# A change to a kernel

A Trainium2 kernel in Tile. Each change is traced through the code before it is run; then its result is given, and at the end why.

## The inputs

From the reference program:

~~~python
kernel_name = 'mk_cond_seq_d4_seqx_r2_1ec00c'
~~~

The reference program's inputs, by name, type and shape:

~~~text
x: float32 [8, 512, 512]
condB_dt: float32 [8]
itok_B_34_63: int32 [8]
fside_Bx16xSxS_0: float32 [8, 16, 512, 512]
itok_B_0_7: int32 [8]
condB_safetyscore: float32 [8]
mask_Bx1xSxS_bk0: bool [8, 1, 512, 512]
L0_cond_A_grid: float32 [2, 512, 512]
L0_cond_B_grid: float32 [3, 512, 512]
L1_cond_W_ada: float32 [512, 1024]
L1_cond_b_ada: float32 [1024]
L1_cond_Wq: float32 [512, 512]
L1_cond_bq: float32 [512]
L1_cond_Wk: float32 [512, 512]
L1_cond_bk: float32 [512]
L1_cond_Wv: float32 [512, 512]
L1_cond_bv: float32 [512]
L1_cond_Wo: float32 [512, 512]
L1_cond_bo: float32 [512]
L1_cond_W1: float32 [512, 2048]
L1_cond_b1: float32 [2048]
L1_cond_W2: float32 [2048, 512]
L1_cond_b2: float32 [512]
L1_cond_g2: float32 [512]
L1_cond_beta2: float32 [512]
L2_cond_Wi: float32 [8, 512, 2048]
L2_cond_bi: float32 [8, 2048]
L2_cond_Wo: float32 [8, 2048, 512]
L2_cond_bo: float32 [8, 512]
L2_cond_gamma: float32 [8, 512]
L2_cond_beta: float32 [8, 512]
L3_cond_U: float32 [512, 32]
L3_cond_V: float32 [512, 32]
L3_cond_safety_bias: float32 [512]
L3_cond_gate_w1: float32 [128, 512]
L3_cond_gate_b1: float32 [128]
L3_cond_gate_w2: float32 [1, 128]
L3_cond_gate_b2: float32 [1]
L3_cond_resp_w: float32 [512, 32]
L3_cond_resp_b: float32 [512]
~~~

## The kernel

This version passes the check below. Parts that the changes do not touch are left out, as marked.

~~~python
import math
from contextlib import ExitStack
import numpy as np
import concourse.bass as bass
import concourse.tile as tile
from concourse import mybir
from concourse.masks import make_identity
from concourse._compat import with_exitstack
F32 = mybir.dt.float32
BF16 = mybir.dt.bfloat16
I32 = mybir.dt.int32
U8 = mybir.dt.uint8
# ... lines 13 to 15 left out
PSUM = bass.MemoryType.PSUM
NB = 8
S = 512
D = 512
P = 128
R = 4
# ... lines 22 to 25 left out
KC = D // P
RK = 32
# ... lines 28 to 33 left out
def fused_kernel(ctx: ExitStack, tc: tile.TileContext, a: dict):
    nc = tc.nc
    const = ctx.enter_context(tc.tile_pool(name="const", bufs=1))
    small = ctx.enter_context(tc.tile_pool(name="small", bufs=4))
    xp = ctx.enter_context(tc.tile_pool(name="xp", bufs=1))
# ... lines 39 to 49 left out
        return xp.tile([P, R, D], F32, name=f"x{b}", tag=f"x{b % 4}", bufs=1)
    xt = {0: x_home(0)}
    wo8 = ctx.enter_context(tc.tile_pool(name="w8", bufs=1))
# ... lines 53 to 58 left out
    def layernorm(dst, src, eps, tag, pin=lambda i: i):
# ... lines 60 to 73 left out
        xp.tile([P, KC, D], F32, name=f"wada{h}", tag=f"x{2 + h}", bufs=1) for h in range(2)
# ... lines 75 to 157 left out
    io = ctx.enter_context(tc.tile_pool(name="io", bufs=1, reuse_waits="tile"))
    g2 = const.tile([P, 2, KC], F32, name="g2")
# ... lines 160 to 163 left out
    wl3 = const.tile([P, KC, RK], F32, name="wl3")
# ... lines 165 to 170 left out
def w8(pool, name):
    return pool.tile([P, KC, D], F32, name=name, tag="w8", bufs=4)
# ... lines 173 to 179 left out
):
    nc = tc.nc
    pin = tc.keep_in_program_order
# ... lines 183 to 186 left out
    def mm(out, lhsT, rhs, start, stop):
        pin(nc.tensor.matmul(out, lhsT=lhsT, rhs=rhs, start=start, stop=stop))
    with ExitStack() as ctx:
        cp = ctx.enter_context(tc.tile_pool(name="coef", bufs=1))
        gp = ctx.enter_context(tc.tile_pool(name="edge", bufs=1))
        ps = ctx.enter_context(tc.tile_pool(name="l0_ps", bufs=1, space=PSUM))
# ... lines 193 to 210 left out
        def rows_in(t, src, r=slice(0, R)):
            nc.sync.dma_start(t[:, r, :], src.rearrange("(p r) j -> p r j", r=R)[:, r, :])
        with tc.tile_pool(name="raw", bufs=1) as rp:
# ... lines 214 to 230 left out
            halves = slice(0, 2), slice(2, 4)
# ... lines 232 to 268 left out
        def add(rows, side=0, sign=0, first=False, last=False):
            for r in (0, 3, 1, 2):
                o = r + side
                turn = 1 + o // R if o in (-1, R) else 1
                mm(acc[r], zi[:, sign, turn : turn + P], rows(o % R), first, last)
# ... lines 274 to 310 left out
        tt(d, q[:, :, 1:513:511], q[:, :, 2:512:509], ALU.subtract)
# ... lines 312 to 317 left out
        ):
            coefs[m] = dram.tile([S + 2 * o, D], F32, name=f"coef_{m}")
            pin(
                nc.gpsimd.dma_start(
                    coefs[m][o : o + S, :].rearrange("(p r) j -> p r j", r=R), w
# ... lines 323 to 326 left out
            if m in "qg":
                pin(nc.gpsimd.dma_start(coefs[m][S + 1 : S + 2, :], w[P - 1 : P, R - 1, :]))
        gab = const.tile([P, R, 2, 4], F32, name="gab")
        tab = small.tile([P, R, 4], F32, name="tab", tag="tab", bufs=1)
        for i, (u, v, o) in enumerate(((ca, cb, 0), (cb, ca, 508))):
            for k, c in enumerate((u, v)):
# ... lines 333 to 340 left out
        for i, (o, w) in enumerate(((0, (-3.0, 3.0, -1.0)), (509, (1.0, -3.0, 3.0)))):
            for k in range(3):
                for dst, src in (
                    (gte[:, 1 : R + 1, i, k : k + 1], b2[:, :, o + k : o + k + 1]),
                    (gte[:, 0 : R + 2 : R + 1, i, k : k + 1], hgs[:, :, i, k : k + 1]),
                ):
                    pin(nc.gpsimd.tensor_scalar_mul(dst, src, w[k]))
        t = wp.tile([P, R, D], F32, name="t")
        tt(t, q[:, :, 2:514], q[:, :, 0:512], ALU.subtract)
# ... lines 350 to 357 left out
        tt(sgn, s2[:, 0:1], s2[:, 1:2], ALU.subtract)
# ... lines 359 to 371 left out
        for p, i in ends:
            u = [(0, 1, 2, 3), (W + 1, W, W - 1, W - 2)][i]
            v = [qe[p, :, c : c + 1] for c in u]
            tt(d[p], v[1], v[2], ALU.subtract)
            stt(v[0], d[p], 3.0, v[3], ALU.mult, ALU.add)
        te = gp.tile([N, 3, W], F32, name="te")
        tt(te, qe[:, :, 2 : W + 2], qe[:, :, 0:W], ALU.subtract)
# ... lines 379 to 386 left out
        stt(se, se, sgn, rr[:, 3, :], ALU.mult, ALU.subtract)
# ... lines 388 to 391 left out
        tt(ab[:, 1, :], ec[:, 11, :], ec[:, 10, :], ALU.subtract)
        tt(ab, ab, fe[:, 0:1, :].to_broadcast([N, 2, W + 2]), ALU.mult)
        g8 = gp.tile([N, 2, 4], F32, name="g8")
        for p, i in ends:
            cols = (slice(1, 5), slice(W - 3, W + 1))[i]
            for k in range(2):
                o = 8 * i + 4 * k
                tt(g8[p, k, :], ab[p, (k, 1 - k)[i], cols], gw[p, o : o + 4], ALU.mult)
# ... lines 400 to 403 left out
        tt(se, se, ab[:, 0, C], ALU.subtract)
        tt(se, se, ab[:, 1, C], ALU.subtract)
# ... lines 406 to 408 left out
        pe = embed(ps)
# ... lines 410 to 430 left out
        for i, k in enumerate(blocks):
# ... lines 432 to 442 left out
        for r in range(R):
            pin(
                nc.vector.tensor_scalar(
                    x[:, r, :], x[:, r, :], mv[:, r, 0:1], rs[:, r : r + 1], ALU.subtract, ALU.mult
# ... lines 447 to 450 left out
def attention_stage(
    tc, a, small, xp, xt, x_home, x1d, grid, ident, sc1, shift, io, wo8, w, rows,
    g2, mhalf, load_w, load_late,
):
    nc = tc.nc
    with ExitStack() as ctx:
        wp = ctx.enter_context(tc.tile_pool(name="aw", bufs=1, reuse_waits="tile"))
        pp = ctx.enter_context(tc.tile_pool(name="ap", bufs=2, reuse_waits="tile"))
        ps = ctx.enter_context(tc.tile_pool(name="a_ps", bufs=1, space=PSUM, reuse_waits="tile"))
        pin = tc.keep_in_program_order
        def mm(out, lhsT, rhs, start, stop):
            pin(nc.tensor.matmul(out, lhsT=lhsT, rhs=rhs, start=start, stop=stop))
        def tp(out, src):
            pin(nc.tensor.transpose(out, src, ident))
        bqk, bvc, bo = rows
        bvr = io.tile([P, KC, P], F32, name="bvr", tag="v0", bufs=2)
        def add_bv():
            pb = ps.tile([P, D], F32, name="pb", tag="m")
# ... lines 469 to 475 stand in the diff
            mask[b, r] = mu
        def mask_out(b, r):
            m = pp.tile([P, S], BF16, name=f"mk_{b}_{r}", tag=f"mk{r}", bufs=1)
            pin(nc.scalar.activation(m, mask[b, r], AF.Copy, scale=NEG))
            mask[b, r] = m
        def load_mask(b, r):
            mask_in(b, r)
            mask_out(b, r)
        def x1_in(b, c):
            tag, bufs = ("tr", 2) if b or c < 2 else (f"s{c}", 1)
# ... lines 486 to 492 stand in the diff
                pin(nc.scalar.activation(tv, trv, AF.Identity, bias=h, scale=g))
            else:
                pin(nc.vector.tensor_scalar(tv, trv, g, h, ALU.mult, ALU.add))
            x1s[b, c] = t
        def x1_back(b, r):
            tr = ps.tile([P, KC, P], F32, name=f"xb_{b}_{r}", tag="tr", bufs=2)
            for c in range(KC):
                tp(tr[:, c, :], x1s[b, c][:, r::R])
            pin(
                nc.vector.tensor_tensor(
                    xt[b][:, r, :], tr.rearrange("p c f -> p (c f)"), bo, ALU.add
                )
            )
        def block(out, lhsT, rhs):
            def half(h):
                for k in (2 * h, 2 * h + 1):
                    mm(out, lhsT(k), rhs(k), k == 0, k == KC - 1)
            return half
        def q_block(b, c, tag="m"):
            pr = ps.tile([P, S], F32, name=f"pq_{b}_{c}", tag=tag)
            half = block(
                pr, lambda k: w["Wq"][:, k, c * P : (c + 1) * P], lambda k: x1s[b, k]
# ... lines 515 to 517 left out
            t = pp.tile([P, S], F32, name=f"qt_{b}_{c}", tag="qt")
# ... lines 519 to 524 left out
            qs[b, c] = t
        def k_block(b, c, tag="m", turn=None):
            pr = ps.tile([P, S], F32, name=f"pk_{b}_{c}", tag=tag)
            for k in range(KC):
                mm(
                    pr, w["Wk"][:, k, c * P : (c + 1) * P], x1s[b, k], k == 0, k == KC - 1
                )
                if k == 1 or k == (2 if turn else 3):
                    yield
                if turn and k == 2:
                    turn(0)
                    turn(1)
            t = pp.tile([P, S], F32, name=f"kt_{b}_{c}", tag="kt")
            pin(nc.scalar.activation(t, pr, AF.Identity, bias=bqk[:, 1, c : c + 1]))
            ks[b, c] = t
            if turn:
                turn(2)
                turn(3)
        def v_block(b, m, tag="m", bufs=1):
            pr = ps.tile([P, D], F32, name=f"pv_{b}_{m}", tag=tag, bufs=bufs)
            half = block(
                pr,
                lambda k: x1s[b, k][:, m * P : (m + 1) * P],
# ... lines 548 to 551 left out
            t = io.tile([P, D], F32, name=f"v_{b}_{m}", tag=f"v{m}", bufs=2)
            pin(nc.scalar.copy(t, pr))
            vs[b, m] = t
        def o_block(b, r, tag="m"):
            o = ps.tile([P, D], F32, name=f"o_{b}_{r}", tag=tag)
            half = block(
                o, lambda k: cts[b, k][:, r * P : (r + 1) * P], lambda k: w["Wo"][:, k, :]
# ... lines 559 to 564 left out
        def gv(out, x, y, op):
            pin(nc.vector.tensor_tensor(out, x, y, op))
            gs["last"] = out[:, 0, 0:1] if len(out.shape) == 3 else out[:, 0:1]
        def coef(n, key, p):
# ... lines 569 to 574 left out
            if key == "g":
                rows = rows[2 : S + 2, :]
            elif key == "q" and p == 2:
                rows, o = rows[2 : S + 2, :], 2
            else:
                rows = rows[0:S, :]
# ... lines 581 to 603 left out
        def grid_gate(i):
            t = gs.pop("last", None)
# ... lines 606 to 608 left out
        def grid_ghosts(n):
# ... lines 610 to 624 left out
            gv(e1, e1, e2[:, 0:R, :], ALU.subtract)
            gs[n, "ghost"] = e1
        def grid_op(n, op):
# ... lines 628 to 638 left out
            elif key == "w":
                t = gs[n, "q", p]
                gv(t, gs[n, "q", p + 1], t, ALU.subtract)
            elif key in "CG":
                gv(e, e, gs.pop((n, key.lower(), p)), ALU.add)
            elif key == "+":
                gv(e[:, :, L], e[:, :, L], gs[n, "q", p][:, :, M], ALU.add)
            elif key == "-":
                gv(e[:, :, M], e[:, :, M], gs.pop((n, "q", p))[:, :, L], ALU.subtract)
            elif key == "A":
                gv(e[:, :, M], e[:, :, M], gs.pop((n, "a", p))[:, :, L], ALU.add)
            elif key == "B":
                gv(e[:, :, L], e[:, :, L], gs.pop((n, "b", p))[:, :, M], ALU.add)
# ... lines 652 to 672 left out
            elif key == "n":
# ... lines 674 to 678 left out
                for r in range(2):
                    pin(
                        nc.scalar.activation(
                            e[:, r, :], e[:, r, :], AF.Identity, bias=sh[:, r : r + 1],
                            scale=rs[:, r : r + 1],
                        )
                    )
        GRID = {
            0: "q0 q1", 1: "e0 | w0", 2: "c0 hh C0", 3: "+0", 4: "-0 g0", 5: "G0 |", 6: "a0 A0",
            7: "b0 B0", 8: "x0 q2", 9: "e1 | w1 c1", 10: "C1 +1", 11: "-1 g1", 12: "G1 s0",
            13: "a1 | A1 b1", 14: "B1 x1", 15: "n0 s1", 16: "n1",
# ... lines 690 to 711 left out
        head, h0, hT0, wi0 = {}, {}, {}, {}
        def head_load(t):
            if t == 1:
                head["x"] = w8(wo8, "x_0")
                nc.sync.dma_start(head["x"], x1d[0])
# ... lines 717 to 720 left out
        def head_stats():
            st = small.tile([P, R, 6], F32, name="h0_st", tag="h0_st", bufs=1)
            mv = small.tile([P, R, 2], F32, name="h0_mv", tag="h0_mv", bufs=1)
            for r in range(R):
                pin(nc.vector.bn_stats(st[:, r, :], head["x"][:, r, :]))
                pin(nc.vector.bn_aggr(mv[:, r, :], st[:, r, :]))
            rs = small.tile([P, R], F32, name="h0_r", tag="h0_r", bufs=1)
            pin(nc.gpsimd.tensor_scalar(rs, mv[:, :, 1], LN_EPS, None, ALU.add))
            pin(nc.gpsimd.tensor_tensor(rs, rs, mhalf, ALU.pow))
            sh = small.tile([P, R], F32, name="h0_s", tag="h0_s", bufs=1)
            pin(nc.gpsimd.tensor_tensor(sh, mv[:, :, 0], rs, ALU.mult))
            pin(nc.gpsimd.tensor_scalar(sh, sh, -1.0, None, ALU.mult))
            head["rs"], head["sh"] = rs, sh
        def head_norm(r):
            rs = head["rs"]
            h0[r] = io.tile([P, D], F32, name=f"h0_{r}", tag=f"v{r}", bufs=2)
            pin(
                nc.scalar.activation(
                    h0[r], head["x"][:, r, :], AF.Identity, bias=head["sh"][:, r : r + 1],
                    scale=rs[:, r : r + 1],
# ... lines 741 to 747 stand in the diff
            pin(
                nc.vector.tensor_scalar(
                    hT0[c], tr.rearrange("f r p -> f (r p)"), g2[:, 0, c : c + 1],
                    g2[:, 1, c : c + 1], ALU.mult, ALU.add,
                )
            )
        def grid_early(j):
            grid_sums(1, j)
            grid_loads(1, j)
        def halves(b):
            for g in (
                q_block(b, 1), k_block(b, 1), q_block(b, 2), k_block(b, 2), o_block(b - 1, 0),
                q_block(b, 3), k_block(b, 3), *(o_block(b - 1, r) for r in (1, 2, 3)),
            ):
                next(g)
                yield
                for _ in g:
                    pass
                yield
        def fill(b, t):
            n = b + 1
            jobs = []
            if b == 0:
                if t == 0:
                    homes = (("m", 1), ("tr", 2), ("tr", 2), ("ctx", 1))
                    for m in range(4):
                        jobs.append(v_block(0, m, *homes[m]))
                        jobs.append(grid_early(j) for j in (m + 3,))
                    jobs.append(grid_early(7) for _ in range(1))
                    jobs.append(mask_out(0, r) for r in (2, 3))
                elif t == 1:
                    jobs.append(add_bv() for _ in range(1))
                elif t in (2, 3, 4, 7):
                    jobs.append(x1_back(0, (2, 3, 4, 7).index(t)) for _ in range(1))
            if n == NB:
                if t == 0:
                    head["fill"] = halves(b)
                jobs.append(
                    next(head["fill"], None)
                    for _ in range({0: 2, 7: 2, 8: 2, 11: 2, 12: 2, 13: 0, 14: 2, 15: 0}.get(t, 1))
                )
            elif t in (0, 4, 8):
                jobs.append(q_block(b, t // 4 + 1))
            elif t in (1, 5, 9):
                turn = (lambda c: x1_in(n, c)) if t == 9 else None
                jobs.append(k_block(b, t // 4 + 1, turn=turn))
            elif t in (2, 3, 6, 7):
                if b:
                    jobs.append(o_block(b - 1, (2, 3, 6, 7).index(t)))
            elif t == 11:
                jobs.append(q_block(n, 0))
            elif t == 13:
                jobs.append(k_block(n, 0))
            else:
                jobs.append(v_block(n, (10, 12, 14, 15).index(t)))
            if n < NB:
                if t in (11, 12, 13, 14):
                    jobs.append(x1_back(n, t - 11) for _ in range(1))
                if t >= 12:
                    jobs.append(load_mask(n, t - 12) for _ in range(1))
            elif t == 8:
                jobs.append(head_stats() for _ in range(1))
            elif t in (10, 11):
                jobs.append(head_norm(r) for r in (2 * t - 20, 2 * t - 19))
            elif t in (13, 15):
                jobs.append(head_turn(c) for c in (t - 13, t - 12))
            for j in jobs:
                yield from j
        bias, ss, sums = {}, {}, {}
        pts, ctxs = {}, {}
        def load_bias(b, c, r):
            for u in range(2):
                hp = 2 * c + u
                bt = pp.tile([P, 2, S], F32, name=f"bt_{b}_{r}_{hp}", tag="bt", bufs=8)
                pin(
                    nc.sync.dma_start(
                        bt,
                        a["bias"][b, 2 * hp : 2 * hp + 2].rearrange("h (p r) k -> r p h k", r=R)[r],
                    )
                )
                bias[b, c, r, u] = bt
        def add_mask(b, c, r):
            for u in range(2):
                bt = bias[b, c, r, u]
                pin(
                    nc.gpsimd.tensor_tensor(
                        bt, bt, mask[b, r][:, None, :].to_broadcast([P, 2, S]), ALU.add
                    )
                )
        def scores(b, c, r):
            for i in range(4):
                s = ps.tile([P, S], F32, name=f"s_{b}_{c}_{r}_{i}", tag=f"s{i}")
                o = i * HD
                mm(
                    s, qs[b, c][o : o + HD, r * P : (r + 1) * P], ks[b, c][o : o + HD, :],
# ... lines 843 to 846 left out
        def softmax(b, c, r, u):
            bt = bias[b, c, r, u]
            for i in range(2):
                h = 2 * u + i
                mn = small.tile([P, 1], F32, name=f"mn_{b}_{c}_{r}_{h}", tag=f"mn{h}")
                pin(
                    nc.vector.tensor_tensor_reduce(
                        bt[:, i, :], ss[h], bt[:, i, :], -1.0, 3.0e38, ALU.add, ALU.min, mn
                    )
                )
                pin(
                    nc.scalar.activation(
                        bt[:, i, :], bt[:, i, :], AF.Exp, bias=mn, scale=-1.0,
                        accum_out=sums[b, c, r][:, h : h + 1],
                    )
                )
        def turned(b, c, r, u):
            bt = bias.pop((b, c, r, u))
            for i in range(2):
# ... lines 866 to 871 left out
                tr = ps.tile([P, KC, P], F32, name=f"tr_{b}_{c}_{r}_{h}", tag="tr", bufs=2)
                for k in range(KC):
                    tp(tr[:, k, :], bt[:, i, k * P : (k + 1) * P])
# ... lines 875 to 879 left out
                if i == 0 and not (u == 0 and t in early):
                    pin(nc.vector.tensor_copy(pt[:, :, r % 2, :], tr))
                else:
                    pin(nc.scalar.copy(pt[:, :, r % 2, :], tr))
        def values(b, c, g):
            if g == 0:
                ctxs[b, c] = ps.tile([P, R, P], F32, name=f"ctx_{b}_{c}", tag="ctx")
            cx = ctxs[b, c]
            p4 = [pts.pop((b, c, g, i)) for i in range(4)]
            for k in range(KC):
                for i in range(4):
                    h = 4 * c + i
                    mm(
                        cx[i * HD : (i + 1) * HD, 2 * g : 2 * g + 2, :],
                        vs[b, k][:, h * HD : (h + 1) * HD], p4[i][:, k, :, :],
                        k == 0, k == KC - 1,
                    )
        def inverse(b, c, r):
            rs = small.tile([P, 4], F32, name=f"rs_{b}_{c}_{r}", tag="rs")
            pin(nc.vector.reciprocal(rs, sums.pop((b, c, r))))
            rw = pp.tile([P, 4, HD], F32, name=f"rw_{b}_{c}_{r}", tag="rw", bufs=4)
            pin(nc.scalar.copy(rw, rs[:, :, None].to_broadcast([P, 4, HD])))
            sums["w", b, c, r] = rw
        def divide(b, c):
            rb = ps.tile([P, R, P], F32, name=f"rb_{b}_{c}", tag="tr", bufs=2)
            for r in range(R):
                tp(rb[:, r, :], sums.pop(("w", b, c, r)).rearrange("p h d -> p (h d)"))
            rbs = pp.tile([P, S], F32, name=f"rbs_{b}_{c}", tag="rbs", bufs=1)
            pin(nc.scalar.copy(rbs, rb.rearrange("f r p -> f (r p)")))
# ... lines 909 to 985 left out
def mlp_stage(tc, a, small, xp, io, wo8, x1d, ident, eidx, sigs, layernorm, rstd_of, phalf, wl3, g2, b1, first):
    nc = tc.nc
    H = 256
    NG = 4
    pin = tc.keep_in_program_order
    with ExitStack() as ctx:
        wp = ctx.enter_context(tc.tile_pool(name="fw", bufs=1, reuse_waits="tile"))
        ap = ctx.enter_context(tc.tile_pool(name="fa", bufs=2, reuse_waits="tile"))
        ps = ctx.enter_context(tc.tile_pool(name="f_ps", bufs=2, space=PSUM, reuse_waits="tile"))
        dp = ctx.enter_context(tc.tile_pool(name="x2_dram", bufs=1, space=bass.MemoryType.DRAM))
        x2d = [dp.tile([P, R, D], F32, name=f"x2d_{b}") for b in range(NB)]
        def mm(out, lhsT, rhs, start, stop):
            pin(nc.tensor.matmul(out, lhsT=lhsT, rhs=rhs, start=start, stop=stop))
        def tp(out, src, idn=ident):
            pin(nc.tensor.transpose(out, src, idn))
        def add(out, x, y, op=ALU.add):
            pin(nc.vector.tensor_tensor(out, x, y, op))
# ... lines 1003 to 1011 left out
        def square(src, other, tag):
            junk = ap.tile([n, D], F32, name=f"junk_{tag}", tag="tmp", bufs=4)
            s = small.tile([n, 1], F32, name=f"{tag}_s", tag=f"{tag}_s")
            pin(nc.vector.tensor_tensor_reduce(junk, src, other, 1.0, 0.0, ALU.mult, ALU.add, s))
# ... lines 1016 to 1023 left out
        def gs_a(i):
            qb = ap.tile([n, D], F32, name=f"qb_{i}", tag="beta", bufs=2)
            for o in (0, RK):
                pin(
                    nc.gpsimd.dma_start(
                        qb[o : o + RK, :], qm[o + i : o + i + 1, None, :].to_broadcast([1, RK, D])
# ... lines 1030 to 1032 left out
        def gs_b(i):
            qb = qbs.pop(i)
# ... lines 1035 to 1041 left out
            if i + 1 < RK:
                gs_a(i + 1)
        lr = {}
        def low_rank(part):
# ... lines 1046 to 1048 left out
            elif part == 1:
                tr = ps.tile([P, KC, n], F32, name="qtr", tag="tr")
                for c in range(KC):
                    tp(tr[:, c, :], qm[:, c * P : (c + 1) * P], ident[:n, :n])
                lr["qd"] = ap.tile([P, KC, n], F32, name="qd", tag="beta", bufs=2)
                pin(nc.vector.tensor_copy(lr["qd"], tr))
            elif part == 2:
                qd = lr["qd"]
                pg = ps.tile([RK, RK], F32, name="pg", tag="tr")
                for c in range(KC):
                    mm(pg, qd[:, c, RK:n], qd[:, c, RK:n], c == 0, c == KC - 1)
                lr["g"] = small.tile([RK, RK], F32, name="gram", tag="gram", bufs=1)
                pin(nc.vector.tensor_copy(lr["g"], pg))
            elif part == 3:
                ph = ps.tile([RK, RK], F32, name="ph", tag="tr")
                mm(ph, lr["g"], qm[0:RK, 0:RK], True, True)
                lr["h"] = small.tile([RK, RK], F32, name="hmat", tag="hmat", bufs=1)
                pin(nc.vector.tensor_copy(lr["h"], ph))
            else:
                pw = ps.tile([P, KC, RK], F32, name="pw", tag="tr")
                for c in range(KC):
                    mm(pw[:, c, :], qm[0:RK, c * P : (c + 1) * P], lr["h"], True, True)
                pin(nc.vector.tensor_copy(wl3, pw))
# ... lines 1072 to 1079 left out
        def load_first():
            nc.sync.dma_start(b2, a["b2"][None, :].to_broadcast([P, D]))
            nc.sync.dma_start(qm[0:RK, :], a["UT"])
            nc.sync.dma_start(qm[RK:n, :], a["VT"])
            nc.sync.dma_start(below, a["c_below"])
        def load_constants():
# ... lines 1086 to 1089 left out
            for r in range(R):
                nc.sync.dma_start(rw[r * RK : (r + 1) * RK, :], a["respT"])
# ... lines 1092 to 1094 left out
        def constants():
# ... lines 1096 to 1098 left out
            for r in range(R):
                pin(nc.gpsimd.memset(ones[r * RK : r * RK + 1, :], 1.0))
        NQ = 2 * NB
        wis, wos, xs, bts, tbs, wss, extra = {}, {}, {}, {}, {}, {}, {}
        wis[0], xs[0], bts[0] = first
# ... lines 1104 to 1109 left out
        def load_wi(q, g):
# ... lines 1111 to 1120 left out
            wis.setdefault(q, {})[g] = t
# ... lines 1122 to 1136 left out
        def load_extra(q):
# ... lines 1138 to 1141 left out
            for n_, bufs in (("bo_e", 1), ("gamma", 2), ("beta", 2)):
                t = ap.tile([P, D], F32, name=f"{n_}_{q}", tag=n_, bufs=bufs)
                nc.sync.dma_start(t, a[n_][one, :].to_broadcast([P, D]))
                rows.append(t)
            cols = ap.tile([P, 2, KC], F32, name=f"cols_{q}", tag="cols")
            for i, n_ in enumerate(("gamma", "beta")):
                nc.sync.dma_start(
                    cols[:, i, :], a[n_][one, :].rearrange("o (k p) -> p (o k)", p=P)
                )
            extra[q] = bi, rows, cols
        def load_x(q):
            xs[q] = w8(wo8, f"x_{q}")
            nc.sync.dma_start(xs[q], x1d[q] if q < NB else x2d[q - NB])
        def add_row(q):
            row = b2 if q < NB else extra[q][1][0]
            gadd(xs[q], xs[q], row[:, None, :].to_broadcast([P, R, D]))
        hs = {}
        def norm(q):
            h = [ap.tile([P, D], F32, name=f"h_{q}_{r}", tag="tmp", bufs=4) for r in range(R)]
            st = small.tile([P, R, 6], F32, name=f"ln1_st_{q}", tag="ln1_st")
            mv = small.tile([P, R, 2], F32, name=f"ln1_mv_{q}", tag="ln1_mv")
            for r in range(R):
                pin(nc.vector.bn_stats(st[:, r, :], xs[q][:, r, :]))
                pin(nc.vector.bn_aggr(mv[:, r, :], st[:, r, :]))
            rs = rstd_of(mv[:, :, 1], LN_EPS, R, "ln1", pin)
            sh = small.tile([P, R], F32, name=f"ln1_s_{q}", tag="ln1_s")
            pin(
                nc.vector.scalar_tensor_tensor(sh, mv[:, :, 0], -1.0, rs, ALU.mult, ALU.mult)
            )
            for r in range(R):
                pin(
                    nc.scalar.activation(
                        h[r], xs[q][:, r, :], AF.Identity, bias=sh[:, r : r + 1],
                        scale=rs[:, r : r + 1],
# ... lines 1176 to 1218 stand in the diff
            w = wis[q][g]
            A = {(i, j): quad(w, j, i) for i in range(2) for j in range(2)}
            s1, s2, s4 = (
                ap.tile([P, 2, H], F32, name=f"ws{i}_{q}_{g}", tag="ws", bufs=6) for i in (1, 2, 4)
            )
            f(s1, A[1, 0], A[1, 1])
            f(s2, s1, A[0, 0], ALU.subtract)
            def rest():
                f(A[1, 0], A[0, 0], A[1, 0], ALU.subtract)
                f(s4, A[0, 1], s2, ALU.subtract)
            if not hold:
                rest()
            wss[q, g] = {
                "A00": A[0, 0], "A01": A[0, 1], "A11": A[1, 1], "S3": A[1, 0],
                "S1": s1, "S2": s2, "S4": s4,
            }
            return rest
        L1 = (("A00", "B00"), ("A01", "B10"), ("S2", "T2"), ("S3", "T3"), ("S1", "T1"),
              ("A11", "T4"), ("S4", "B11"))
        def run(q, hooks):
            def go(s):
                for f in hooks.get(s, []):
                    f()
            func = AF.Gelu_apprx_sigmoid if q < NB else AF.Gelu
            bi = b1 if q < NB else extra[q][0]
            x = xs[q]
            acts, ss = {}, {}
            def act_quad(g, i, j):
                return acts[g][:, 2 * j : 2 * j + 2, H * i : H * i + H]
            def s13(g):
                ss[g] = io.tile([P, 2, H], F32, name=f"s_{q}_{g}", tag=f"v{g}", bufs=2)
                add(ss[g], act_quad(g, 1, 0), act_quad(g, 1, 1))
                add(act_quad(g, 1, 0), act_quad(g, 0, 0), act_quad(g, 1, 0), ALU.subtract)
            for g in range(NG):
                acts[g] = ap.tile([P, KC, D], F32, name=f"act_{q}_{g}", tag=f"act{g}", bufs=1)
                out = {
                    (i, j): acts[g][:, 2 * i : 2 * i + 2, H * j : H * j + H]
                    for i in range(2) for j in range(2)
                }
                def gelu(i):
                    for k in (2 * i, 2 * i + 1):
                        j = 4 * g + k
                        pin(
                            nc.scalar.activation(
                                acts[g][:, k, :], acts[g][:, k, :], func, bias=bi[:, j : j + 1]
                            )
                        )
                p = []
                for m, (an, bn) in enumerate(L1):
                    go(7 * g + m)
                    A, B = wss[q, g][an], tbs[q][bn]
                    u = ps.tile([P, 2, H], F32, name=f"u_{q}_{g}_{m}", tag="u", bufs=6)
# ... lines 1271 to 1277 stand in the diff
                    if m == 0:
                        u1 = ap.tile([P, 2, H], F32, name=f"u1_{q}_{g}", tag="tmp", bufs=4)
                        pin(nc.scalar.copy(u1, p[0]))
                    elif m == 1:
                        add(out[0, 0], p[1], u1)
                    elif m == 2:
                        u2 = ap.tile([P, 2, H], F32, name=f"u2_{q}_{g}", tag="tmp", bufs=4)
                        add(u2, p[2], u1)
                        if g:
                            s13(g - 1)
                    elif m == 3:
                        u3 = ap.tile([P, 2, H], F32, name=f"u3_{q}_{g}", tag="tmp", bufs=4)
                        add(u3, p[3], u2)
                    elif m == 4:
                        add(out[1, 1], p[4], u3)
                        add(u2, p[4], u2)
                    elif m == 5:
# ... lines 1295 to 1300 left out
            tvs = extra["t", q]
            def second(s, A, B, each=None):
                y = ps.tile([P, 2, H], F32, name=f"y_{q}_{s}", tag="u", bufs=6)
                for g in range(NG):
# ... lines 1305 to 1307 left out
                    for i in range(2):
                        for m in range(2):
                            mm(
                                y[:, m, :], A(g)[:, i, m * P : (m + 1) * P], B(g)[:, i, :],
# ... lines 1312 to 1319 left out
            def b(i, j):
                return lambda g: quad(wo[g], i, j)
            yu = ap.tile([P, 2, H], F32, name=f"yu_{q}", tag="yu", bufs=1)
            def t2s2(g):
                gadd(tvs[g], quad(wo[g], 1, 1), tvs[g], ALU.subtract)
                add(ss[g], ss[g], act_quad(g, 0, 0), ALU.subtract)
            def t4s4(g):
                gadd(quad(wo[g], 1, 0), quad(wo[g], 1, 0), tvs[g], ALU.subtract)
                add(act_quad(g, 0, 1), act_quad(g, 0, 1), ss[g], ALU.subtract)
            p1 = second(28, lambda g: act_quad(g, 0, 0), b(0, 0))
            pin(nc.scalar.copy(yu, p1))
# ... lines 1331 to 1348 left out
            else:
                for m in range(2):
                    y = ps.tile([P, H], F32, name=f"y_{q}_52_{m}", tag="u", bufs=6)
                    for g in range(NG):
                        if g % 2 == 0:
                            go(52 + 2 * m + g // 2)
                        for i in range(2):
                            mm(
# ... lines 1357 to 1360 left out
        def t13(q, g):
            w = wos[q][g]
            t = io.tile([P, 2, H], F32, name=f"t_{q}_{g}", tag=f"v{g}", bufs=2)
            gadd(t, quad(w, 0, 1), quad(w, 0, 0), ALU.subtract)
            gadd(quad(w, 0, 1), quad(w, 1, 1), quad(w, 0, 1), ALU.subtract)
            extra.setdefault(("t", q), {})[g] = t
        outs = {}
        def tail_norm(q, rows):
            if q not in outs:
                outs[q] = dict(
                    ft=ap.tile([P, P], F32, name=f"ft_{q}", tag="ft"), pooled=[],
                )
            v = [xs[q][:, r, :] for r in rows]
            layernorm(v, v, LN_EPS2, "ln2", pin)
        def tail_gamma(q, rows):
            gamma = extra[q][1][1]
            m = xs[q][:, rows[0] : rows[-1] + 1, :]
            pin(
                nc.vector.tensor_tensor(
# ... lines 1380 to 1385 stand in the diff
            if cs[0] == 0:
                t["sum"] = small.tile([P, KC], F32, name=f"pool_{q}_{rows[0]}", tag="pool")
                t["pooled"].append(t["sum"])
                t["ys"] = {}
            n_ = len(rows)
            for c in cs:
                tr = ps.tile([P, n_, P], F32, name=f"ytr_{q}_{rows[0]}_{c}", tag="tr")
                for i, r in enumerate(rows):
                    tp(tr[:, i, :], xs[q][:, r, c * P : (c + 1) * P])
                y = ap.tile([P, n_, P], F32, name=f"yT_{q}_{rows[0]}_{c}", tag="tmp", bufs=4)
                pin(
                    nc.scalar.activation(
                        y, tr, AF.Identity, bias=cols[:, 1, c : c + 1],
                        scale=cols[:, 0, c : c + 1], accum_out=t["sum"][:, c : c + 1],
                    )
                )
                t["ys"][c] = y
        def tail_feats(q, rows, tag="tr", bufs=2):
            ys = outs[q]["ys"]
# ... lines 1405 to 1414 stand in the diff
            pooled = outs[q]["pooled"]
            pg = ps.tile([P, 1], F32, name=f"pg_{q}", tag="tr")
            for c in range(KC):
                mm(pg, gw1[:, c, :], pooled[0][:, c : c + 1], c == 0, c == KC - 1)
            h1 = small.tile([P, 1], F32, name=f"h1_{q}", tag="h1")
            pin(nc.vector.tensor_scalar(h1, pg, 1.0 / S, gb1, ALU.mult, ALU.add))
            pin(nc.vector.tensor_scalar(h1, h1, 0.0, None, ALU.max))
            outs[q]["h1"] = h1
        def strength(q, also=None):
            pz = ps.tile([P, 1], F32, name=f"pz_{q}", tag="tr")
            mm(pz, gw2, outs[q]["h1"], True, True)
            if also:
                also(*range(R))
            st = small.tile([P, 1], F32, name=f"st_{q}", tag="st")
            pin(nc.scalar.activation(st, pz, AF.Sigmoid, bias=gb2))
            add(st, st, sigs[:, q - NB : q - NB + 1], ALU.mult)
            outs[q]["st"] = st
        def add_beta(q):
            x, st, beta = xs[q], outs[q]["st"], extra[q][1][2]
            pin(nc.vector.scalar_tensor_tensor(beta, rb, st, beta, ALU.mult, ALU.add))
            gadd(x, x, beta[:, None, :].to_broadcast([P, R, D]))
        def tail_sum(q, r):
            ft, m = outs[q]["ft"], slice(r * RK, (r + 1) * RK)
            po = outs[q]["po", r] = ps.tile(
                [P, D], F32, name=f"po_{q}_{r}", tag="u", bufs=6
            )
            mm(po, ft[m, :], rw[m, :], True, True)
        def tail_add(q, r):
            x, t = xs[q], outs[q]
# ... lines 1444 to 1455 left out
        def last_row(m, y):
            x, r, t = xs[q15], 2 + m, outs[q15]
            gamma, beta = extra[q15][1][1:]
            o = x[:, r, 0:H]
# ... lines 1460 to 1465 left out
            def scaled():
                pin(
                    nc.vector.tensor_scalar(
                        x[:, r, :], x[:, r, :], mv[:, 0:1], rs, ALU.subtract, ALU.mult
# ... lines 1470 to 1474 left out
            z["tr"] = [
                ps.tile([P, 2, 2, P], F32, name=f"ytr_{q15}_2_{c}", tag="tr") for c in range(2)
# ... lines 1477 to 1479 left out
            for k in range(R):
                po = t["po", k] = ps.tile([P, D], F32, name=f"po_{q15}_{k}", tag="u", bufs=6)
                mm(po, ones[k * RK : (k + 1) * RK, :], rb[k * RK : (k + 1) * RK, :], True, False)
            scaled()
            last_turn(1)
            pg = ps.tile([P, 1], F32, name=f"pg_{q15}", tag="u", bufs=6)
            for c in range(KC):
                mm(pg, gw1[:, c, :], t["pooled"][0][:, c : c + 1], c == 0, False)
            cols, ys = extra[q15][2], []
            pool = small.tile([P, KC], F32, name="z_pool", tag="pool")
            for c in range(KC):
                v = ap.tile([P, 2, P], F32, name=f"yT_{q15}_2_{c}", tag="tmp", bufs=4)
                pin(
                    nc.scalar.activation(
                        v, z["tr"][c // 2][:, c % 2, :, :], AF.Identity, bias=cols[:, 1, c : c + 1],
                        scale=cols[:, 0, c : c + 1], accum_out=pool[:, c : c + 1],
                    )
                )
                ys.append(v)
            tail_gamma(q15, range(R))
            add(x, x, beta[:, None, :].to_broadcast([P, R, D]))
            pf = ps.tile([P, P], F32, name=f"pf_{q15}_2", tag="u", bufs=6)
            for c in range(KC):
                for i in range(2):
                    r = 2 + i
                    mm(
                        pf[r * RK : (r + 1) * RK, :], wl3[:, c, :], ys[c][:, i, :],
                        c == 0, c == KC - 1,
                    )
                mm(pg, gw1[:, c, :], pool[:, c : c + 1], False, c == KC - 1)
            h1 = small.tile([P, 1], F32, name=f"h1_{q15}", tag="h1")
            pin(nc.scalar.activation(h1, pg, AF.Relu, bias=gb1, scale=1.0 / S))
            pin(nc.scalar.copy(t["ft"][2 * RK :, :], pf[2 * RK :, :]))
            t["h1"] = h1
            def response(*rows):
                for r in rows:
                    m = slice(r * RK, (r + 1) * RK)
                    mm(t["po", r], t["ft"][m, :], rw[m, :], False, True)
# ... lines 1518 to 1527 left out
        def last_turn(m):
            for c in range(KC):
                tp(
                    z["tr"][c // 2][:, c % 2, m, :],
                    xs[q15][:, 2 + m, c * P : (c + 1) * P],
                )
        def at(hooks, s, f, *args):
            hooks.setdefault(s, []).append(lambda: f(*args))
# ... lines 1536 to 1539 left out
        gadd(g, tbs[0]["T4"](1)[:, 0:1], tbs[0]["T4"](1)[:, 0:1])
        w_quads(0, 1, gadd)
        for q in range(NQ):
            hooks = {}
            nx = q + 1 if q + 1 < NQ else None
            at(hooks, 0, load_wo, q)
            if nx:
                if nx >= NB:
                    at(hooks, 45, load_extra, nx)
                at(hooks, 2, load_x, nx)
                for g in range(NG):
                    at(hooks, 7 * (g + 1), load_wi, nx, g)
            if 1 <= q <= NB:
                at(hooks, 4, lambda q=q: nc.sync.dma_start(x2d[q - 1], xs[q - 1]))
            at(hooks, 2 if q else 26, add_row, q)
            at(hooks, 7, w_quads, q, 2, gadd)
            at(hooks, 14, w_quads, q, 3, gadd)
            for g in range(NG):
# ... lines 1558 to 1566 stand in the diff
            if q < NB:
                for i, s in enumerate((4, 18, 30, 53) if q else (18, 24, 30, 53)):
                    at(hooks, s, gs_b, 4 * q + i)
            if q == 0:
                at(hooks, 8, gs_a, 0)
                at(hooks, 10, load_constants)
                at(hooks, 38, constants)
            if q == NB:
                for i, s in enumerate((5, 11, 14, 16, 20)):
                    at(hooks, s, low_rank, i)
            elif q > NB:
# ... lines 1578 to 1585 stand in the diff
                at(hooks, 41, strength, o)
                at(hooks, 42, add_beta, o)
                for r in range(R):
                    at(hooks, 45, tail_sum, o, r)
                    at(hooks, (47, 48, 49, 51)[r], tail_add, o, r)
            if q == NQ - 1:
                half = range(0, 2)
                at(hooks, 49, tail_norm, q, half)
                for c in range(KC):
                    at(hooks, (51, 52, 53, 53)[c], tail_turn, q, half, [c])
            run(q, hooks)
def shape_constants():
    half = D // 2
    f = np.exp(np.arange(half, dtype=np.float32) * np.float32(-math.log(10000.0) / (half - 1)))
    sel = np.zeros((2 * RK, RK, 2 * RK), np.float32)
    below = np.zeros((2 * RK, RK), np.float32)
    for i in range(RK):
        sel[i, i, :RK] = 1.0
        sel[RK + i, i, RK:] = 1.0
        below[i + 1 : RK, i] = -1.0
        below[RK + i + 1 :, i] = -1.0
# ... lines 1607 to 1614 left out
def lay_out(i):
    def columns(v):
        return v.reshape(-1, P).T
    x, A, B = i["x"], i["L0_cond_A_grid"], i["L0_cond_B_grid"]
    sides = []
    for A_, B_ in ((A, B), (A[:, ::-1], B[:, ::-1])):
        sides.append(np.concatenate([A_[0, :3], B_[0, :4], B_[2, :3], A_[1, :1], B_[1, :1]]))
    arrays = {
# ... lines 1623 to 1625 left out
        "bias": i["fside_Bx16xSxS_0"],
        "eidx": i["itok_B_0_7"],
        "safety": i["condB_safetyscore"],
        "mask": i["mask_Bx1xSxS_bk0"],
        "A": A,
        "B": B,
        "edge_f": np.concatenate([x[:, :4], x[:, : S - 5 : -1]]),
# ... lines 1633 to 1638 left out
        "g2": columns(i["L1_cond_g2"]),
# ... lines 1640 to 1660 left out
def kernel(**inputs):
# ... lines 1662 to 1665 left out
    aps = {
        n: nc.dram_tensor(f"in_{n}", v.shape, mybir.dt.from_np(v.dtype), kind="ExternalInput").ap()
        for n, v in arrays.items()
    }
    aps["out"] = nc.dram_tensor("out_0", (NB, S, D), F32, kind="ExternalOutput").ap()
# ... lines 1671 to 1674 left out
~~~

## The check

Each version is built for the chip and then run in the instruction-level simulator with its race detector on. The run must end, and the outputs must be finite and agree with the reference within bounds. A version can fail by a data race, a semaphore race, a deadlock, NaN or inf, wrong values, a read of memory that it has not written, or a refusal by the build. The simulator fills memory that was never written with NaN and refuses most reads of bytes that still belong to an earlier tile. Tile gives a tile its slot at its first write; tiles of one tag take their slots in the order in which the code first writes them, while other ready work may be reordered; a deadlock over slots is found when the kernel is built. The race detector takes semaphore waits and drains, with what follows from them, as order. Queue order serves between TensorE's matmuls and transposes, except in the row-tile case below; on another engine it does not order a compute instruction's write after an earlier compute instruction's read, whatever the distance. It also counts as data races, when nothing orders them, two engines on one PSUM bank and 32-partition quadrant, reads included; two matmuls from different row tiles of one tiling mode into one bank and quadrant; and two Pool instructions in which different Q7 cores both read or both write the same 16 partitions, the cores being counted from each operand's start partition. A wait on an engine's compute instruction covers its earlier compute instructions. Most reads of SBUF or PSUM bytes last written under another tensor's name are refused, padding included.

## Change 1, to the kernel above

~~~diff
--- before.py
+++ after.py
@@ -469,7 +469,7 @@
             for k in range(KC):
                 mm(pb, bvr[:, k, :], w["Wo"][:, k, :], k == 0, k == KC - 1)
             pin(nc.vector.tensor_tensor(bo, pb, bo, ALU.add))
-        mask, x1s, qs, ks, vs, cts = {}, {}, {}, {}, {}, {}
+        mask, x1s, x1t, qs, ks, vs, cts = {}, {}, {}, {}, {}, {}, {}
         def mask_in(b, r):
             mu = pp.tile([P, S], U8, name=f"mu_{b}_{r}", tag="mu", bufs=2)
             pin(nc.sync.dma_start(mu, a["mask"][b, 0].rearrange("(p r) k -> r p k", r=R)[r]))
@@ -486,7 +486,9 @@
             tr = ps.tile([P, R, P], F32, name=f"xtr_{b}_{c}", tag=tag, bufs=bufs)
             for r in range(R):
                 tp(tr[:, r, :], xt[b][:, r, c * P : (c + 1) * P])
-            t = io.tile([P, S], F32, name=f"x1_{b}_{c}", tag="x1", bufs=4)
+            if c == 0:
+                x1t[b] = io.tile([P, KC, S], F32, name=f"x1_{b}", tag="x1", bufs=1)
+            t = x1t[b][:, c, :]
             tv, trv = t.rearrange("f (p r) -> f p r", r=R), tr.rearrange("f r p -> f p r")
             g, h = sc1[:, c, b : b + 1], shift[:, c, b : b + 1]
             if c % 2:
@@ -741,7 +743,9 @@
                 )
             )
         def head_turn(c):
-            hT0[c] = io.tile([P, S], F32, name=f"hT0_{c}", tag="x1", bufs=4)
+            if c == 0:
+                head["hT"] = io.tile([P, KC, S], F32, name="hT0", tag="x1", bufs=1)
+            hT0[c] = head["hT"][:, c, :]
             tr = ps.tile([P, R, P], F32, name=f"h0tr_{c}", tag="m")
             for r in range(R):
                 tp(tr[:, r, :], h0[r][:, c * P : (c + 1) * P])
@@ -1176,43 +1180,71 @@
                     )
                 )
             hs[q] = h
-        def turn(q, c):
-            t = io.tile([P, S], F32, name=f"bt_{q}_{c}", tag="x1", bufs=4)
-            tr = ps.tile([P, R, P], F32, name=f"btr_{q}_{c}", tag="tr")
-            for r in range(R):
-                src = hs[q][r] if q < NB else xs[q][:, r, :]
-                tp(tr[:, r, :], src[:, c * P : (c + 1) * P])
-            trv = tr.rearrange("f r p -> f (r p)")
-            if q < NB:
-                pin(
-                    nc.scalar.activation(
-                        t, trv, AF.Identity, bias=g2[:, 1, c : c + 1], scale=g2[:, 0, c : c + 1]
-                    )
-                )
-            else:
-                pin(nc.scalar.copy(t, trv))
-            bts.setdefault(q, {})[c] = t
+        blks = {}
+        def rows32(q, r, src):
+            if r == 0:
+                blks[q] = w8(wo8, f"tt_{q}").rearrange("p k d -> p (k d)").rearrange(
+                    "p (b r j) -> p b r j", r=R, j=RK
+                )
+            pin(
+                nc.vector.transpose(
+                    blks[q][:, :, r, :], src.rearrange("p (b j) -> p b j", j=RK)
+                )
+            )
+        def spread(q):
+            t = io.tile([P, KC, 4, R * RK], F32, name=f"bt_{q}", tag="x1", bufs=1)
+            src = blks.pop(q).rearrange("p (c m) r j -> p c m (r j)", m=4)
+            for o in range(4):
+                for m in range(4):
+                    eng = nc.scalar if m % 2 else nc.sync
+                    pin(
+                        eng.dma_start(
+                            t[m * RK : (m + 1) * RK, :, o, :],
+                            src[o * RK : (o + 1) * RK, :, m, :],
+                        )
+                    )
+            return t
+        def by_rows(t, c):
+            return t[:, c, :, :].rearrange("p o (r j) -> p r o j", r=R)
+        bt = {}
+        def turn(q):
+            bt[q] = spread(q)
+            bts[q] = {c: by_rows(bt[q], c) for c in range(KC)}
+        def scale(q, c):
+            v = bt[q][:, c, :, :]
+            pin(
+                nc.scalar.activation(
+                    v, v, AF.Identity, bias=g2[:, 1, c : c + 1], scale=g2[:, 0, c : c + 1]
+                )
+            )
+        def as_rows(t, like):
+            halves = [t[:, k, :] for k in range(2)]
+            if len(like.shape) == 4:
+                return [h.rearrange("p (r o j) -> p r o j", r=2, j=RK) for h in halves]
+            return halves
         def b_quads(q, hold=False):
             def b(i, k, j):
-                return bts[q][2 * i + k][:, H * j : H * j + H]
+                v = bts[q][2 * i + k]
+                return v[:, 2 * j : 2 * j + 2, :, :] if len(v.shape) == 4 else v[:, H * j : H * j + H]
             t1, t2, t4 = (
-                ap.tile([P, 2, H], F32, name=f"tb{i}_{q}", tag=f"tb{i}", bufs=1) for i in range(3)
+                as_rows(ap.tile([P, 2, H], F32, name=f"tb{i}_{q}", tag=f"tb{i}", bufs=1), b(0, 0, 0))
+                for i in range(3)
             )
             for k in range(2):
-                add(t1[:, k, :], b(0, k, 1), b(0, k, 0), ALU.subtract)
-                add(t2[:, k, :], b(1, k, 1), t1[:, k, :], ALU.subtract)
+                add(t1[k], b(0, k, 1), b(0, k, 0), ALU.subtract)
+                add(t2[k], b(1, k, 1), t1[k], ALU.subtract)
             def rest():
                 for k in range(2):
                     add(b(0, k, 1), b(1, k, 1), b(0, k, 1), ALU.subtract)
                 for k in range(2):
-                    add(t4[:, k, :], b(1, k, 0), t2[:, k, :], ALU.subtract)
+                    add(t4[k], b(1, k, 0), t2[k], ALU.subtract)
             if not hold:
                 rest()
             tbs[q] = {
                 "B00": lambda k: b(0, k, 0), "B10": lambda k: b(1, k, 0),
                 "B11": lambda k: b(1, k, 1), "T3": lambda k: b(0, k, 1),
-                "T1": lambda k: t1[:, k, :], "T2": lambda k: t2[:, k, :],
-                "T4": lambda k: t4[:, k, :],
+                "T1": lambda k: t1[k], "T2": lambda k: t2[k],
+                "T4": lambda k: t4[k],
             }
             return rest
         def w_quads(q, g, f, hold=False):
@@ -1271,7 +1303,7 @@
                     for i in range(2):
                         for k in range(2):
                             mm(
-                                u[:, i, :], A[:, k, i * P : (i + 1) * P], B(k),
+                                as_rows(u, B(k))[i], A[:, k, i * P : (i + 1) * P], B(k),
                                 i == 0 and k == 0, i == 1 and k == 1,
                             )
                     p.append(u)
@@ -1380,6 +1412,23 @@
                     m, m, gamma[:, None, :].to_broadcast([P, len(rows), D]), ALU.mult
                 )
             )
+        def tail_spread(q):
+            t = spread(q)
+            outs[q]["raw"] = t
+        def tail_scale(q, c):
+            cols, t = extra[q][2], outs[q]
+            if c == 0:
+                t["sum"] = small.tile([P, KC], F32, name=f"pool_{q}", tag="pool")
+                t["pooled"].append(t["sum"])
+                t["ys"] = {}
+            v = t["raw"][:, c, :, :]
+            pin(
+                nc.scalar.activation(
+                    v, v, AF.Identity, bias=cols[:, 1, c : c + 1],
+                    scale=cols[:, 0, c : c + 1], accum_out=t["sum"][:, c : c + 1],
+                )
+            )
+            t["ys"][c] = by_rows(t["raw"], c)
         def tail_turn(q, rows, cs):
             cols = extra[q][2]
             t = outs[q]
@@ -1405,10 +1454,10 @@
             pf = ps.tile([P, P], F32, name=f"pf_{q}_{rows[0]}", tag=tag, bufs=bufs)
             for c in range(KC):
                 for i, r in enumerate(rows):
-                    mm(
-                        pf[r * RK : (r + 1) * RK, :], wl3[:, c, :], ys[c][:, i, :],
-                        c == 0, c == KC - 1,
-                    )
+                    o, y = pf[r * RK : (r + 1) * RK, :], ys[c][:, i]
+                    if len(y.shape) == 3:
+                        o = o.rearrange("f (o j) -> f o j", j=RK)
+                    mm(o, wl3[:, c, :], y, c == 0, c == KC - 1)
             m = slice(rows[0] * RK, (rows[-1] + 1) * RK)
             pin(nc.vector.tensor_copy(outs[q]["ft"][m, :], pf[m, :]))
         def gate(q):
@@ -1558,9 +1607,15 @@
                 at(hooks, 18 + 2 * g, t13, q, g)
             if nx:
                 if nx < NB:
-                    at(hooks, 33, norm, nx)
-                for c in range(KC):
-                    at(hooks, 41 + 2 * c, turn, nx, c)
+                    at(hooks, 29, norm, nx)
+                for r in range(R):
+                    at(hooks, 34 + r, lambda r=r, n=nx: rows32(
+                        n, r, hs[n][r] if n < NB else xs[n][:, r, :]
+                    ))
+                at(hooks, 38 if q <= NB else 40, turn, nx)
+                if nx < NB:
+                    for c in range(KC):
+                        at(hooks, 45 + c, scale, nx, c)
                 at(hooks, 50, b_quads, nx)
                 at(hooks, 46, w_quads, nx, 0, gadd)
                 at(hooks, 50, w_quads, nx, 1, gadd)
@@ -1578,8 +1633,11 @@
                 every = range(R)
                 o = q - 1
                 at(hooks, 8, tail_norm, o, every)
+                for r in range(R):
+                    at(hooks, 14 + 2 * r, lambda r=r, o=o: rows32(o, r, xs[o][:, r, :]))
+                at(hooks, 28, tail_spread, o)
                 for c in range(KC):
-                    at(hooks, 29 + 2 * c, tail_turn, o, every, [c])
+                    at(hooks, 34 + c, tail_scale, o, c)
                 at(hooks, 37, tail_gamma, o, every)
                 at(hooks, 38, tail_feats, o, every)
                 at(hooks, 39, gate, o)
~~~

### Trace

Step 1. Hunks in diff order.
- A dict `x1t` is added in attention.
- `x1_in`: four `x1` tiles of [P, S] become one tile `[P, KC, S]`, tag `x1`, `bufs=1`, made at c == 0.
- `head_turn`: the same merge for `hT0`.
- `turn` is replaced by `rows32` (VectorE 32x32 transposes into a `w8` slot), `spread` (16 DMAs on SP and ACT into tag `x1`), `by_rows` and `scale`. `b_quads` gets `as_rows`.
- The L1 matmul output goes through `as_rows(u, B(k))[i]`.
- `tail_spread` and `tail_scale` are new, and `tail_feats` takes a 3-D moving operand.
- Hooks for nx: `norm` moves from 33 to 29, `rows32` runs at 34 to 37, `turn` at 38 or 40, `scale` at 45 to 48.
- Hooks for the tail: `rows32` at 14, 16, 18, 20, `tail_spread` at 28, `tail_scale` at 34 to 37.

Step 2. Space of `x1`. Four slots of 512 x 4 = 2 KiB become one of 8 KiB. The total is the same.

Step 3. Does the merged `x1` slot lock up in `k_block` at t == 9? In `k_block(b, 3, turn)`, `turn(0)` and `turn(1)` run after the k = 2 matmul and before k = 3. The write of `x1_{b+1}` (VectorE for c = 0, ScalarE for c = 1) now waits for the whole of `x1_b`, whose last reader is the k = 3 matmul. TensorE meets the eight transposes of c = 0 and c = 1 first. They go to tag `tr` with `bufs=2`, one slot each, so neither needs the other's evacuation. The k = 3 matmul follows with no dependence on the new tile. The copies then go ahead, and `turn(2)` and `turn(3)` come after the `kt` activation. Taking the pins as per-engine order, no cycle forms here.

Step 4. `head_turn(0)` at t = 13 of b = 7 needs `x1_7` free. `halves` advances 2 at t = 0, one each at 1 to 6 (8), 2 at 7 (10), 2 at 8 (12), then 13 at t = 9 and 14 at t = 10. `k_block(7, 3)` is the seventh generator and ends at advance 14. The slot is free before t = 13.

Step 5. Layout of `rows32` and `spread`. The block view is (b r j) = 16 x 4 x 32 = 2048 elements, the size of the `w8` tile. After the transpose, `blks[32o+i, b, r, j]` holds row p = 32o+j, feature 32b+i. `spread` puts source partitions 32o, m, into `t[32m.., c, o, r*32+j]`, with b = 4c+m. So t holds feature 128c+32m+i for row (r, 32o+j). `by_rows` gives dims r, o, j, whose flattening is r*128+p, the same column order as the removed `f (r p)`. Values agree. All four r are written before the DMAs read, and the 16 DMAs cover all 128 partitions and all four o.

Step 6. Shapes of the matmuls. `v[:, 2*j : 2*j + 2, :, :]` is [P, 2, 4, 32], 256 columns; `u[:, i, :]` viewed as r=2, j=32 has the same dims. For q = 0, `hT0[c]` is 2-D, so `as_rows` returns plain halves, and `tbs[0]["T4"](1)[:, 0:1]` still works. In the tail, `ys[c][:, i]` is [P, 4, 32] and the output takes the matching view.

Step 7. Slots of `x1` in the MLP. The L1 reads of `bts[q]` end at go(27). `turn(nx)` at 38 takes the slot after them. For q > NB, `tail_spread` takes it at 28, `tail_scale` works at 34 to 37, `tail_feats` reads at 38, and `turn` takes it at 40. Each holder's readers precede the next writer.

Step 8. Slots of `w8`, four of them. For q > NB, `xs[q-1]`, `xs[q]` and `xs[q+1]` hold three; `tt_{q-1}` holds the fourth from 14 to 28, and `tt_{q+1}` from 34 to 40. Four are enough on the printed users; the homes of `wos` are in omitted lines.

Step 9. What does moving `norm` from 33 to 29 do to tag `tmp`? `norm` makes four tiles: `name=f"h_{q}_{r}", tag="tmp", bufs=4`. They fill the tag. Their new readers are the VectorE transposes of `rows32` at 34, 35, 36 and 37, so no slot returns before the VectorE instruction of hook 34.

Other users of `tmp` are u1, u2, u3 in L1 (over by 28), `yT` in the tail, and `square`:
`junk = ap.tile([n, D], F32, name=f"junk_{tag}", tag="tmp", bufs=4)`
`pin(nc.vector.tensor_tensor_reduce(junk, ...))`.
`square` stands beside `gs_a` and `gs_b`, the steps that orthogonalize the rows of `qm`. The hook line is unchanged: `(4, 18, 30, 53) if q else (18, 24, 30, 53)`. In the old version hook 30 came before `norm` at 33, and the h tiles were read by TensorE at 41 to 47, so 53 came after. In the new version hook 30 lies between 29 and 34.

Step 10. First trip, q = 0, nx = 1. Hook 29: h_1_0 to h_1_3 are first written by ScalarE and take all four slots. Hook 30: `gs_b(2)`. If it calls `square`, its junk is the fifth tile of the tag, and its pinned VectorE write waits for the release of an h tile. That release waits for `rows32(1, 0, ...)`, a pinned VectorE transpose that comes later in program order. VectorE cannot reach the transpose before the reduce, and the reduce cannot get its slot before the transpose. First writes of a tag keep code order, so junk cannot go ahead of the h tiles either. The cycle would repeat for q = 1 to 6.

Step 11. Is the call certain? The body of `gs_b` (lines 1035 to 1041) is left out. `square` needs a caller, takes n-partition operands, and returns a row-wise product sum, which the orthogonalization needs at each step; `gs_a` loads the broadcast row `qb` that would be the other operand. The old placement at 30 before 33 and 53 after 47 fits such a use. So it is likely but not printed.

Step 12. Remaining places. `tail_scale` writes in place with an accumulator over [P, 4, 128] on ScalarE, SBUF to SBUF; nothing forbids it. The DMAs issued from ACT wait on VectorE and TensorE work already issued. Tile names `tt_{q}` and `bt_{q}` occur twice for q = 8 to 14; the Trainium skill does not say whether that matters.

Step 13. Weighing. Data layout, `x1` reuse and `w8` reuse close. The one open fault is the `tmp` tag: four h tiles held from 29 to 34 with a junk write on the same engine at 30. The forecast is a slot deadlock found at the build, with the doubt resting on the omitted body of `gs_b`.

Verdict before the run: it deadlocks (chance of passing: 24 in 100).

### Result

The version deadlocked.

~~~text
DeadlockException: Deadlock detected!
Tile wo_1_0_12144 (needed by I-12145, InstDMACopy from kernel.py::176) is waiting for a slot of tag 'wo0' of pool 'fw' (bufs=1); all of that tag's slots are held by wo_0_0_11568.
Tile wo_1_1_12146 (needed by I-12147, InstDMACopy from kernel.py::176) is waiting for a slot of tag 'wo1' of pool 'fw' (bufs=1); all of that tag's slots are held by wo_0_1_11570.
Tile wo_1_2_12148 (needed by I-12149, InstDMACopy from kernel.py::176) is waiting for a slot of tag 'wo2' of pool 'fw' (bufs=1); all of that tag's slots are held by wo_0_2_11572.
Tile wo_1_3_12150 (needed by I-12151, InstDMACopy from kernel.py::176) is waiting for a slot of tag 'wo3' of pool 'fw' (bufs=1); all of that tag's slots are held by wo_0_3_11574.
Tile wi_2_0_12225 (needed by I-12226, InstDMACopy from kernel.py::174) is waiting for a slot of tag 'x0' of pool 'xp' (bufs=1); all of that tag's slots are held by wi_1_0_11629.
Tile wi_2_1_12288 (needed by I-12289, InstDMACopy from kernel.py::174) is waiting for a slot of tag 'x1' of pool 'xp' (bufs=1); all of that tag's slots are held by wi_1_1_11705.
Tile wi_2_2_12375 (needed by I-12376, InstDMACopy from kernel.py::174) is waiting for a slot of tag 'x2' of pool 'xp' (bufs=1); all of that tag's slots are held by wi_1_2_11792.
Tile wi_2_3_12438 (needed by I-12439, InstDMACopy from kernel.py::174) is waiting for a slot of tag 'x3' of pool 'xp' (bufs=1); all of that tag's slots are held by wi_1_3_11874.
Tile junk_gn_11908 (needed by I-11910, InstCustomDveAnt from kernel.py::1019) is waiting for a slot of tag 'tmp' of pool 'fa' (bufs=4); all of that tag's slots are held by h_1_0_11880, h_1_1_11881, h_1_2_11882, h_1_3_11883.
If the tiles on a line above must be live at the same time, raise bufs= for their tag or give some of them another tag.
  line 1729, in kernel: with tile.TileContext(nc) as tc:
~~~

## Trying a fix

Steps 9 and 10 found it: junk_gn_11908 is the fifth `tmp` tile, and h_1_0_11880 to h_1_3_11883 hold all four slots. The `wo` and `wi` lines are later loads behind it. The `norm` hook at 29 is at fault; it must follow hook 30.

~~~diff
--- before.py
+++ after.py
@@ -1608,5 +1608,5 @@
             if nx:
                 if nx < NB:
-                    at(hooks, 29, norm, nx)
+                    at(hooks, 33, norm, nx)
                 for r in range(R):
                     at(hooks, 34 + r, lambda r=r, n=nx: rows32(
~~~

At 33 the h tiles are first written after the junk of hook 30, and `rows32` at 34 to 37 reads them before the `gs_b` of hook 53. No printed `tmp` user falls between in trips 0 to 6. No space is added. The remaining risk is a fault hidden by the early stop: the block transposes, the four-dimensional matmul views, or the shared `x1` slot in the tail trips. Chance of passing: 69 in 100.

The patched version passed the check.

The pass confirms that moving `norm` behind hook 30 removes the deadlock; nothing was run on a chip. This cures the fault for the check, giving up the change's earlier `norm`. The try names the "junk of hook 30" as fact, though `gs_b`'s body is left out. "it must follow hook 30" is too strong: moving that `gs_b` past hook 37 is another place to mend, which the tries leave untested.

## Why change 1 failed

Slots come from the tag's `bufs`, and queue order comes from the code's pins: a pinned write cannot wait for a slot that only a later pinned instruction of its own engine can free. In the original kernel the reduce stood ahead of the h tiles, and their readers were on TensorE, so that VectorE did not wait on itself.

On a chip. The build stops while the instructions are being ordered, so no program exists and nothing reaches a chip.

The trace in hindsight. The trace's forecast was right, and steps 9 and 10 decided it. Step 11 rested on the left-out body of `gs_b`; the message shows the waiting pair, though not the caller. Step 8 left the home of the `wos` tiles open; the message puts them in pool `fw`, so they take no `w8` slot. Step 12's doubt about `tt_{q}` and `bt_{q}` made twice is settled for the check: the patched version still makes both and passes.

To carry over. When a change moves a producer that fills every slot of a shared tag, or moves its readers to another engine, list the tag's other users between the new first write and the new last read, and check whether one of them is pinned ahead of the readers on their engine, or on another engine ahead of work that the readers wait for.
